# A change to a kernel

A Trainium2 kernel in raw Bass. Each change is traced through the code before it is run; then its result is given, and at the end why.

## The inputs

The reference program's inputs, by name, type and shape:

~~~text
x: float32 [8, 256, 128]
ctx_1024: float32 [8, 256, 128]
L0_attn_W_qkv: float32 [384, 128]
L0_attn_b_qkv: float32 [384]
L0_attn_W_out: float32 [128, 128]
L0_attn_b_out: float32 [128]
L0_xattn_Wq: float32 [128, 128]
L0_xattn_bq: float32 [128]
L0_xattn_Wk: float32 [128, 128]
L0_xattn_bk: float32 [128]
L0_xattn_Wv: float32 [128, 128]
L0_xattn_bv: float32 [128]
L0_ffn_scores: float32 [512, 8]
L0_ffn_expert_weights: float32 [512, 2]
L0_ffn_top_experts: int32 [512, 2]
L0_ffn_w1: float32 [128, 1024]
L0_ffn_w2: float32 [1024, 128]
L1_attn_W_qkv: float32 [384, 128]
L1_attn_b_qkv: float32 [384]
L1_xattn_Wq: float32 [128, 128]
L1_xattn_bq: float32 [128]
L1_xattn_Wk: float32 [128, 128]
L1_xattn_bk: float32 [128]
L1_xattn_Wv: float32 [128, 128]
L1_xattn_bv: float32 [128]
L1_xattn_Wo: float32 [128, 128]
L1_xattn_bo: float32 [128]
L1_ffn_routing_token: float32 [128]
L1_ffn_gamma_l: float32 [128]
L1_ffn_w1_l: float32 [64, 128]
L1_ffn_b1_l: float32 [64]
L1_ffn_w2_l: float32 [128, 64]
L1_ffn_b2_l: float32 [128]
L1_ffn_gamma_h: float32 [128]
L1_ffn_w1_h: float32 [512, 128]
L1_ffn_b1_h: float32 [512]
L1_ffn_w2_h: float32 [128, 512]
L1_ffn_b2_h: float32 [128]
~~~

## The kernel

This version passes the check below. Parts that the changes do not touch are left out, as marked.

~~~python
import concourse.bass as bass
from concourse import mybir
from contextlib import ExitStack
import numpy as np
fp32 = mybir.dt.float32
bf16 = mybir.dt.bfloat16
int32 = mybir.dt.int32
ALU = mybir.AluOpType
ACT = mybir.ActivationFunctionType
AX = mybir.AxisListType
B, S, D = 8, 256, 128
P = 128
NT = S // P
H, DH = 16, 8
HP = H // 2
ROWS = P // 2
MAXROW = ROWS - 2
UW = DH + 1
TERMS = ((0, 0), (0, 1), (0, 2), (1, 0), (1, 1), (2, 0))
STACKED = 16 * 2 * len(TERMS)
G = 4
NG = H // G
EPS = 1e-5
L = 4
FT = 4
NF = 8
NC = 5
KEFF = 144.0
TOPK = 128
JUST_BELOW = -1e-37
NEVER_ABOVE = 3e38
BLOCKS = (25, 24)
LEVEL0 = 62.0
RANKED = 5
TOP = 80.0
LN2 = float(np.log(2.0))
KV_AT = {-2: (15, 15, 15), -1: (1, 4, 7, 10, 13)}
FIRST = (0, 1, B, B + 1, B + 2)
AHEAD = 2
AHEAD_C = 3
SELF = (0, 2)
CROSS, CAUSAL, LAST = 1, 2, 3
MIDDLE = ((CROSS, 2), (CROSS, 0), (CROSS, 1), (CROSS, 3), (CAUSAL, 2), (CROSS, 4), (CROSS, 5), (CAUSAL, 3), (LAST, 2), (CAUSAL, 4),
          (CROSS, 6), (CROSS, 7), (CAUSAL, 5), (LAST, 3), (CAUSAL, 6), (CAUSAL, 0), (CAUSAL, 7), (CAUSAL, 1), (LAST, 4))
WORK = tuple((0, b) for b in range(B)) + MIDDLE + tuple((LAST, b) for b in (5, 6, 7, 0, 1))
MID_END = B + len(MIDDLE)
IS_MID = tuple(l in (CROSS, CAUSAL) for l, b in WORK)
LAST_AT = tuple(n for n in range(len(WORK)) if WORK[n][0] == LAST)
FFN_STEP = B + 10
LAST_ITEM = MID_END - 2
BUSY = {(-3, 0): 10, (-3, 5): 2, (-3, 9): 4, (-2, 0): 2, (-2, 5): 2, (-2, 9): 3, (-1, 4): 3, (-1, 10): 3,
        (0, 1): 1, (0, 2): 1, (0, 3): 1, (0, 4): 2}
def build(nc, t):
    ctx = ExitStack()
    with ctx:
        def sb(name, shape, dt=fp32):
            return ctx.enter_context(nc.sbuf_tensor(name + "_sb", shape, dt))
        def ps(name, shape, dt=fp32):
            return ctx.enter_context(nc.psum_tensor(name, shape, dt))
        def sem(name):
            return ctx.enter_context(nc.semaphore(name))
        x_all = sb("x_all", [P, B * NT, D])
        ctxT = sb("ctxT", [P, B * S])
        ident = sb("ident", [P, P])
# ... lines 65 to 80 left out
        def max_rows(s3, a):
            return stack[MAXROW::ROWS, s3, a]
# ... lines 83 to 134 left out
        def row():
            first = next(rows_free)
            return stack_free[0:B, first:first + S]
# ... lines 138 to 171 left out
        xnT_psum, xnT_ready, qk_psum, qk_ready = sem("xnT_psum"), sem("xnT_ready"), sem("qk_psum"), sem("qk_ready")
        part1_ready, rest_ready, parts_ready = sem("part1_ready"), sem("rest_ready"), sem("parts_ready")
        v_psum, v_ready = sem("v_psum"), sem("v_ready")
        bv_ready, fold_psum, bias_folded = sem("bv_ready"), sem("fold_psum"), sem("bias_folded")
        stacked, first_keys = [sem(f"stacked{i}") for i in range(3)], sem("first_keys")
        s1_psum, max_ready, maxT_psum, maxT_ready = sem("s1_psum"), sem("max_ready"), sem("maxT_psum"), sem("maxT_ready")
# ... lines 178 to 189 left out
        f_xnT_psum, f_xnT_ready, f_h_psum, f_h_ready, f_y_psum, f_wsum_ready, f_x = (
            sem("f_xnT_psum"), sem("f_xnT_ready"), sem("f_h_psum"), sem("f_h_ready"), sem("f_y_psum"), sem("f_wsum_ready"), sem("f_x"))
# ... lines 192 to 204 left out
        MANY = (0, B)
        def wait_stacked(eng, n):
            if n == 0:
                eng.wait_ge(first_keys, STACKED // 2)
            eng.wait_ge(stacked[n % 3], STACKED * (n // 3 + 1) - (STACKED // 2 if n % 3 == 0 else 0))
        def has(n, lo):
            return lo <= n < lo + B
        def layer(n):
            return WORK[n][0]
        def batch(n):
            return WORK[n][1]
        def place_of(l, b):
            return WORK.index((l, b))
        def mid(n):
            return sum(IS_MID[:n])
        def prepared(i, lo):
            if lo == 0 and i + 3 < B + AHEAD:
                return i + 3
            if lo == B and lo + AHEAD_C <= i + 3 < lo + B:
                return item(i + 3)
            return None
        def v_count(n):
            return sum(l != CROSS for l, b in WORK[:n + 1])
        def in_middle(n):
            return B + AHEAD <= n < MID_END
        def ahead(i, d):
            return [i + d] if in_middle(i + d) else []
        def at(lo, first, second):
            return second if lo else first
        def steps_of(lo):
            return range(-3, B) if lo == 0 else range(B, 2 * B)
        def item(m):
            return m if m < B else LAST_AT[m - B]
        def tiles(n):
            return slice(NT * batch(n), NT * batch(n) + NT)
        def last_tiles(b):
            return tiles(LAST_AT[b])
        def many(n):
            return n if n < B else B + LAST_AT.index(n)
        def first_bank(c):
            if H * B <= c < H * (B + 1):
                return s1_ps[2] if c % 2 else s1_ps[(mid(FFN_STEP) + 1) % 2]
            return s1_ps[c % 3]
        out_ps2 = out_ps[:, :].rearrange("p (t q) -> p t q", q=S)
        def max_column(h):
            return h // 8 * 8 + h % 2 * 4 + h // 2 % 4
        def max_head(h):
            return h ^ 1
        def up_bank(c):
            return (s1_ps if c < NC else s2_ps)[c % 2][:, :, :].rearrange("p t q -> p (t q)")
        def max_bank(n, hf):
            return (peek_bf if n == B else prep_bf)[0:DH, hf if n == B else 0, :]
        def expert_bank(k):
            return s2_ps[k % 2][:, 0, 0:D]
        def heavy_bank(b):
            return s1_ps[b % 2][:, 0, :].rearrange("p (t d) -> p t d", d=D)
        def light_bank(b):
            return (prep_ps, out_ps2)[b % 2][:, 0, :].rearrange("p (t d) -> p t d", d=D)
        def split(eng, m):
            n, u, w = m, m % 2, item(m) % 2
            eng.wait_ge(qk_ready, 2 * item(m) + 2)
            if m >= 1:
                eng.wait_ge(parts_ready, m)
            if m >= 2:
                wait_stacked(eng, m - 2)
            eng.tensor_copy(parts[:, u, :, 0, :], qkf[:, w]).then_inc(part1_ready, 1)
            eng.wait_ge(part1_ready, n + 1)
            eng.tensor_tensor(rest[:, :, :], qkf[:, w], parts[:, u, :, 0, :], ALU.subtract).then_inc(rest_ready, 1)
            eng.tensor_tensor(parts[:, u, :, 1, :], qkf[:, w], parts[:, u, :, 0, :], ALU.subtract).then_inc(rest_ready, 1)
            eng.wait_ge(rest_ready, 2 * n + 2)
            eng.tensor_tensor(parts[:, u, :, 2, :], rest[:, :, :], parts[:, u, :, 1, :], ALU.subtract).then_inc(parts_ready, 1)
            eng.wait_ge(parts_ready, n + 1)
        @block.sync
        def _(sp):
            def load_x(c):
                tiles = slice(4 * c, 4 * c + 4)
                sp.dma_start(x_all[:, tiles, :], t["x"].rearrange("b (t p) d -> p (b t) d", p=P)[:, tiles, :]).then_inc(x_in[c], 16)
            def load_b_vo(ls, landed):
                sp.dma_start(b_vo[:, ls, :, :].rearrange("p l w d -> p (l w d)"),
                             t["b_vo"][ls].rearrange("l w d -> (l w d)").partition_broadcast(P)).then_inc(landed, 16)
# ... lines 285 to 289 left out
            def fill_stack(s3):
                sp.wait_ge(stack_clear, s3 + 1)
                sp.dma_start(max_rows(s3, 1), one_rows[:, :].unsqueeze(1).broadcast_to([2, HP, S])).then_inc(filled[s3], 16)
# ... lines 293 to 335 left out
        def _(pool):
# ... lines 337 to 347 left out
            def clear_stack(s3):
                pool.memset(stack[:, s3].rearrange("p a h n -> p (a h n)").bitcast(fp32), 0.0).then_inc(stack_clear, 1)
            clear_stack(0)
            def rstd_step_(n):
                u = n % 2
                pool.wait_ge(mv_ready, NT * (n + 1))
                pool.tensor_scalar(rstd[:, u, :], mv[:, u, :, 1], EPS, None, ALU.add).then_inc(rstd_step, 1)
                pool.wait_ge(rstd_step, n + 1)
                pool.tensor_tensor(rstd[:, u, :], rstd[:, u, :], minus_half[:, 0:NT], ALU.pow).then_inc(rstd_ready, 1)
            def add_bias(m):
                n = item(m)
                l = layer(n)
                pool.wait_ge(bias_folded, 1 if l == 0 else 2)
                pool.wait_ge(xn_ready, n + 1)
                x2 = x_all[:, tiles(n), :]
                pool.tensor_tensor(x2, x2, b_vo[:, l, 1:2, :].broadcast_to([P, NT, D]), ALU.add).then_inc(biased, 1)
            def value_bias(n):
                pool.wait_ge(xn_ready, n + 1)
                x2 = x_all[:, tiles(n), :]
                pool.tensor_tensor(x2, x2, b_vo[:, CAUSAL, 0:1, :].broadcast_to([P, NT, D]), ALU.add).then_inc(value_biased, 1)
            def load_first_keys():
                pool.wait_ge(parts_ready, 1)
                for r, (jq, jk) in enumerate(TERMS):
                    pool.dma_start(stack[r::DH, 0, 1], parts[:, 0, 1, jk, :]).then_inc(first_keys, 16)
            def v_ctx_bias(b):
                if b == 0:
                    pool.wait_ge(b_rest_in, 16)
                pool.wait_ge(kv_copied, 2 * b + 2)
                pool.tensor_tensor(v_ctx[:, b], v_ctx[:, b], b_vo[:, 1, 0:1, :].broadcast_to([P, NT, D]), ALU.add).then_inc(v_ctx_ready, 1)
            def mask_of_ranks():
                pool.memset(rank_mask[:, :, :], 0.0).then_inc(mask_ready, 1)
                pool.wait_ge(mask_ready, 1)
                for k in range(NT):
                    pool.affine_select(out=rank_mask[:, k, :], in_=rank_mask[:, k, :], compare_op=ALU.is_ge, fill=JUST_BELOW,
                                       base=-k * P, pattern=[[1, S]], channel_multiplier=-1).then_inc(mask_ready, 1)
                    pool.wait_ge(mask_ready, 2 * k + 2)
                    pool.affine_select(out=rank_mask[:, k, :], in_=rank_mask[:, k, :], compare_op=ALU.not_equal, fill=NEVER_ABOVE,
                                       base=-k * P, pattern=[[1, S]], channel_multiplier=-1).then_inc(mask_ready, 1)
# ... lines 386 to 403 left out
            def light_bias_(b):
                if b == 0:
                    pool.wait_ge(d_in, 96)
                pool.wait_ge(xr_ready, b + 1)
                x2 = x_all[:, last_tiles(b), :]
                pool.tensor_tensor(x2, x2, d_b2[:, 1:2, :].broadcast_to([P, NT, D]), ALU.add).then_inc(light_bias, 1)
            def xr_last():
                b = B - 1
                pool.wait_ge(rn_ready, B)
                pool.wait_ge(xrT_psum, b - 1)
                for k in range(NT):
                    i = pool.tensor_scalar(xr[:, b % 2, k, :], x_all[:, last_tiles(b).start + k, :], z_mv[:, b, k, 0:1], xr_scale[:, b, k:k + 1],
                                           ALU.subtract, ALU.mult)
                i.then_inc(xr_ready, 1)
            def f_rstd_step():
                pool.wait_ge(f_mv_ready, FT)
                pool.tensor_scalar(f_rstd[:, :], f_mv[:, :, 1], EPS, None, ALU.add).then_inc(f_rstd_ready, 1)
                pool.wait_ge(f_rstd_ready, 1)
                pool.tensor_tensor(f_rstd[:, :], f_rstd[:, :], minus_half[:, :], ALU.pow).then_inc(f_rstd_ready, 1)
            for lo in MANY:
                if lo == B:
                    mask_of_ranks()
                    for n in range(B, MID_END):
                        rstd_step_(n)
                        if n == FFN_STEP:
                            f_rstd_step()
                        if layer(n - 1) == CAUSAL:
                            value_bias(n - 1)
                for n in range(lo, lo + B):
                    if n == 0:
                        rstd_step_(0)
                        rstd_step_(1)
                        clear_stack(1)
                        clear_stack(2)
                        load_first_keys()
                    elif 2 <= n < B or n >= B + AHEAD_C:
                        rstd_step_(item(n))
                    add_bias(n)
                    if lo == B and n >= lo + 5:
                        z_norms(n - lo - 5)
                    if lo == B and n >= lo + 6:
                        light_bias_(n - lo - 6)
                    if n not in FIRST:
# ... lines 447 to 462 left out
        def _(act):
            def exps(n, h):
                c = H * n + h
                act.wait_ge(s2_psum, c + 1)
                if c >= 8:
                    act.wait_ge(pv_psum, c // G - 1)
                act.activation(probT[:, c % 8], s2_ps[c % 2][:, :, :], ACT.Exp, scale=DH ** -0.5).then_inc(exp_ready, 1)
            def xnT_copy(n):
                bank = pv_ps[0] if in_middle(n) else prep_ps
                act.wait_ge(xnT_psum, n + 1)
                if n >= 2:
                    if layer(n - 2) == CROSS:
                        act.wait_ge(qk_psum, n - 1)
                    else:
                        act.wait_ge(v_psum, v_count(n - 2))
                act.activation(xnT[:, n % 2, :], bank[:, 0, :], ACT.Copy).then_inc(xnT_ready, 1)
            def qk_copy(n):
                act.wait_ge(qk_psum, n + 1)
                if n >= 2:
                    if IS_MID[n - 2]:
                        act.wait_ge(sc_psum, mid(n - 2) + 1)
                    else:
                        act.wait_ge(parts_ready, many(n - 2) + 1)
                if n == 0:
                    act.wait_ge(w_in, 48)
                for a in range(1 if layer(n) == CROSS else 2):
                    act.activation(qkf[:, n % 2, a, :], prep_ps[:, a, :], ACT.Identity,
                                   bias=b_qkv[:, layer(n), a:a + 1]).then_inc(qk_ready, 2 if layer(n) == CROSS else 1)
            def kv_copy(b):
                act.wait_ge(kv_psum, b + 1)
                act.activation(k_ctx[:, S * b:S * b + S], s2_ps[b % 2][:, 0, :], ACT.Identity,
                               bias=b_qkv[:, 1, 1:2]).then_inc(kv_copied, 1)
                act.activation(v_ctx[:, b].rearrange("p t d -> p (t d)"), s2_ps[b % 2][:, 1, :], ACT.Copy).then_inc(kv_copied, 1)
            def max_copy(n, hf):
                act.wait_ge(maxT_psum, 2 * n + hf + 1)
                if n >= 2:
                    act.wait_ge(max_in[(n - 2) % 3][hf], 16 * ((n - 2) // 3 + 1))
                act.activation(maxrow[:, n % 2, hf, :], max_bank(n, hf)[:, 0:S], ACT.Copy).then_inc(maxT_ready, 1)
            def place_max(n, hf):
                u, s3 = n % 2, n % 3
                act.wait_ge(maxT_ready, 2 * n + hf + 1)
                act.dma_start(max_rows(s3, 0)[:, HP // 2 * hf:HP // 2 * (hf + 1), :], maxrow[:, u, hf, :]).then_inc(max_in[s3][hf], 16)
            def u_copy(n):
                act.wait_ge(pv_psum, NG * n + NG)
                if n >= 2:
                    act.wait_ge(u_psum, n - 1)
                act.activation(uT[:, n % 2], pv_ps[0][:, :, :], ACT.Copy).then_inc(uT_ready, 1)
            def v_copy(m):
                n = item(m)
                act.wait_ge(v_psum, v_count(n))
                if m in (0, 2):
                    act.wait_ge(v_aug_ready, m + 2)
                if m >= 4:
                    act.wait_ge(pv_psum, NG * (m - 3))
                act.activation(v_aug[:, m % 4, :, :, 0:DH].rearrange("p t h d -> p (t h) d"),
                               prep_ps[:, 0, :].rearrange("p (h d) -> p h d", d=DH), ACT.Copy).then_inc(v_ready, 1)
            def v_copy_one(n):
                r = mid(n)
                act.wait_ge(v_psum, v_count(n))
                if r >= 2:
                    act.wait_ge(o1_psum, r - 1)
                act.activation(v_one[:, r % 2].rearrange("p t d -> p (t d)"), pv_ps[1][:, 0, :], ACT.Copy).then_inc(v_ready, 1)
            def v_copy_ahead(m):
                act.wait_ge(v_psum, v_count(item(m)))
                act.wait_ge(pv_psum, NG * (m - 3))
                act.activation(v_aug[:, m % 4, :, :, 0:DH].rearrange("p t h d -> p (t h) d"),
                               pv_ps[1][:, 0, :].rearrange("p (h d) -> p h d", d=DH), ACT.Copy).then_inc(v_ready, 1)
            def value_biases():
                act.wait_ge(pool_const, 4)
                act.wait_ge(w_in, 48)
                for e, l in enumerate((0, 3)):
                    act.activation(bv_cols[:, e, :], ident[:, :], ACT.Identity, bias=b_qkv[:, l, 2:3], scale=0.0).then_inc(bv_ready, 1)
            def xrT_copy(b):
                act.wait_ge(xrT_psum, b + 1)
                act.activation(xrT[:, S * b:S * b + S], prep_ps[:, 0, :], ACT.Copy).then_inc(xrT_ready, 1)
            def hidden(q, f):
                c = NC * q + f
                act.wait_ge(d_h_psum, c + 1)
                if q >= 2:
                    act.wait_ge(d_y_psum, 4 * (q - 1))
                act.activation(d_hT[:, q % 2, f, :], up_bank(c), ACT.Gelu, bias=d_b1[:, f:f + 1]).then_inc(d_h_ready, 1)
            def oT_copy(n):
                act.wait_ge(oT_psum, n + 1)
                if n >= 2:
                    act.wait_ge(y_psum, n - 1)
                act.activation(oT[:, n % 2, :], out_ps[:, 0:S], ACT.Copy).then_inc(oT_ready, 1)
            def softmax_exps(n):
                r = mid(n)
                act.wait_ge(bias_ready, r + 1)
                if r >= 2:
                    act.wait_ge(probT_psum, r - 1)
                for k in range(NT):
                    w = P if layer(n) == CAUSAL and k == 0 else S
                    act.activation(prob[:, r % 2, k, 0:w], s1_ps[r % 2][:, k, 0:w], ACT.Exp, bias=negbias[:, r % 2, k:k + 1],
                                   scale=D ** -0.5, accum_out=den[:, r % 2, k:k + 1]).then_inc(prob_ready, 1)
            def probT_copy(n):
                r = mid(n)
                w = 3 * P if layer(n) == CAUSAL else 4 * P
                act.wait_ge(probT_psum, r + 1)
                if r >= 2:
                    act.wait_ge(o1_psum, r - 1)
                act.activation(probT1[:, r % 2, 0:w], s2_ps[r % 2][:, :, :].rearrange("p t q -> p (t q)")[:, 0:w],
                               ACT.Copy).then_inc(probT_ready, 1)
            def f_xnT_copy():
                act.wait_ge(f_xnT_psum, 1)
                act.activation(f_xnT[:, :], pv_ps[1][:, :, :].rearrange("p t q -> p (t q)"), ACT.Copy).then_inc(f_xnT_ready, 1)
            def expert_gelus(first, end):
                for f in range(first, end):
                    act.wait_ge(f_h_psum, f + 1)
                    act.activation(f_hT[:, f, :], s2_ps[f % 2][:, :, :].rearrange("p t q -> p (t q)"),
                                   ACT.Gelu_apprx_tanh).then_inc(f_h_ready, 1)
            def load_ctx(part):
                half = slice(part * B * S // 2, (part + 1) * B * S // 2)
                act.dma_start(ctxT[:, half], t["ctxT"][:, half]).then_inc(ctx_in[part], 16)
            act.wait_ge(x_in[0], 16)
            load_ctx(0)
            load_ctx(1)
            for lo in MANY:
                if lo == B:
                    for i in range(B, MID_END):
                        if i > B and IS_MID[i - 1]:
                            probT_copy(i - 1)
                        if i == B:
                            u_copy(B - 1)
                        if i == FFN_STEP:
                            f_xnT_copy()
                        for n in ahead(i, 1):
                            qk_copy(n)
                        if i == B:
                            xnT_copy(B + 2)
                            oT_copy(B - 1)
                        if IS_MID[i]:
                            softmax_exps(i)
                        for n in ahead(i, 2):
                            if i != B:
                                xnT_copy(n)
                        if i == FFN_STEP + 1:
                            act.wait_ge(maxT_psum, 2 * B + 2)
                            for hf in range(2):
                                max_copy(B, hf)
                                place_max(B, hf)
                        for n in ahead(i, 1):
                            if layer(n) == CAUSAL:
                                v_copy_one(n)
                            elif layer(n) == LAST:
                                v_copy_ahead(many(n))
                        if i == FFN_STEP:
                            expert_gelus(0, NF)
                kv_done = 0 if lo == 0 else B
                for i in steps_of(lo):
                    x = prepared(i, lo)
                    for h in range(H):
                        if has(i, lo):
                            exps(i, h)
                        if h == 1 and has(i - 1, lo):
                            u_copy(i - 1)
                        if h == 3 and has(i, lo) and i != B:
                            max_copy(i, 1)
                        if h == 4 and has(i, lo) and i != B:
                            place_max(i, 1)
                        if h == 3 and x is not None:
                            xnT_copy(x)
# ... lines 625 to 641 left out
            def shift_exp(j):
                act.wait_ge(shifted_ready, j + 1)
                act.activation(e_row[:, :], shifted[:, :], ACT.Exp).then_inc(e_ready, 1)
            def branch_copies(q):
                for b in (2 * q, 2 * q + 1):
                    act.wait_ge(d_y_psum, 2 * b + 1)
                    act.activation(heavy[:, NT * b:NT * b + NT, :], heavy_bank(b), ACT.Copy).then_inc(heavy_copied, 1)
                    act.wait_ge(d_y_psum, 2 * b + 2)
                    act.activation(x_all[:, last_tiles(b), :], light_bank(b), ACT.Copy).then_inc(light_done, 1)
            def hiddens(q, chunks):
                for f in chunks:
                    hidden(q, f)
# ... lines 654 to 672 left out
        def _(dve):
            dve.memset(one_rows[:, :], 1.0).then_inc(ones_ready, 1)
            def prepare_v_aug(slots, count):
                dve.memset(v_aug[:, slots].rearrange("p s t h d -> p (s t h d)"), 0.0).then_inc(v_aug_ready, 1)
                dve.wait_ge(v_aug_ready, count + 1)
                dve.memset(v_aug[:, slots, :, :, DH:DH + 1].rearrange("p s t h d -> p (s t h) d"), 1.0).then_inc(v_aug_ready, 1)
            prepare_v_aug(slice(0, 2), 0)
            def ln_stats(n):
                u, l = n % 2, layer(n)
                if l == 0 and n % 2 == 0:
                    dve.wait_ge(x_in[n // 2], 16)
                if l == CROSS:
                    dve.wait_ge(x_ready, batch(n) + 1)
                if l == CAUSAL:
                    dve.wait_ge(x_mid, mid(place_of(CROSS, batch(n))) + 1)
                    if batch(n) < FT // NT:
                        dve.wait_ge(f_x, FT)
                if l == LAST:
                    dve.wait_ge(x_mid, mid(place_of(CAUSAL, batch(n))) + 1)
                for k in range(NT):
                    dve.bn_stats(stats[:, u, k, :], x_all[:, tiles(n).start + k, :]).then_inc(stats_ready, 1)
                for k in range(NT):
                    dve.wait_ge(stats_ready, NT * n + k + 1)
                    dve.bn_aggr(mv[:, u, k, :], stats[:, u, k, :]).then_inc(mv_ready, 1)
            def ln_apply(n):
                u = n % 2
                dve.wait_ge(rstd_ready, n + 1)
                if n >= 2:
                    dve.wait_ge(xnT_psum, n - 1)
                for k in range(NT):
                    i = dve.tensor_scalar(xn[:, u, k, :], x_all[:, tiles(n).start + k, :], mv[:, u, k, 0:1], rstd[:, u, k:k + 1],
                                          ALU.subtract, ALU.mult)
                    if k == NT - 1:
                        i.then_inc(xn_ready, 1)
            def fold_bias(e):
                bank = (out_ps[:, 0:D], prep_ps[:, 0, 0:D])[e]
                dve.wait_ge(fold_psum, e + 1)
                b_out = b_vo[:, (0, 3)[e], 1, :]
                dve.tensor_tensor(b_out, bank, b_out, ALU.add).then_inc(bias_folded, 1)
            def row_max(n, h):
                c = H * n + h
                dve.wait_ge(s1_psum, c + 1)
                if h == 0 and n >= 2:
                    dve.wait_ge(maxT_psum, 2 * (n - 1))
                dve.tensor_reduce(negmax[:, n % 2, :, max_column(max_head(h))], first_bank(c)[:, :, :], axis=AX.X, op=ALU.max,
                                  negate=True).then_inc(max_ready, 1)
            def normalise(n):
                u = n % 2
                dve.wait_ge(u_psum, n + 1)
                if n >= 2:
                    dve.wait_ge(oT_psum, n - 1)
                strips = out_ps[:, :].rearrange("p (j e) -> p j e", e=32)
                dve.reciprocal(den_inv[:, :, :], strips[:, :, DH:2 * UW:UW]).then_inc(inv_ready, 1)
                dve.wait_ge(inv_ready, n + 1)
                dve.tensor_tensor(o_tok[:, u].rearrange("p t (j s d) -> p (t j) s d", s=2, d=DH),
                                  strips[:, :, 0:2 * UW].rearrange("p j (s e) -> p j s e", e=UW)[:, :, :, 0:DH],
                                  den_inv[:, :, :].unsqueeze(3).broadcast_to([P, H, 2, DH]), ALU.mult).then_inc(o_ready, 1)
            def residual(n):
                dve.wait_ge(y_psum, n + 1)
                dve.wait_ge(biased, n + 1)
                x2 = x_all[:, tiles(item(n)), :]
                dve.tensor_tensor(x2, out_ps[:, 0:S].rearrange("p (t d) -> p t d", d=D), x2, ALU.add).then_inc(x_ready, 1)
            def softmax_bias(n):
                r = mid(n)
                sc = s1_ps[r % 2]
                dve.wait_ge(sc_psum, r + 1)
                if layer(n) == CAUSAL:
                    for k in range(NT):
                        dve.tensor_tensor(sc[:, k, k * P:(k + 1) * P], sc[:, k, k * P:(k + 1) * P], causal[:, :],
                                          ALU.add).then_inc(mask_step, 1)
                    dve.wait_ge(mask_step, NT * sum(l == CAUSAL for l, b in WORK[:n + 1]))
                    dve.tensor_reduce(negbias_raw[:, r % 2, 0:1], sc[:, 0, 0:P], axis=AX.X, op=ALU.max,
                                      negate=True).then_inc(negmax1_ready, 1)
                    dve.tensor_reduce(negbias_raw[:, r % 2, 1:2], sc[:, 1, :], axis=AX.X, op=ALU.max,
                                      negate=True).then_inc(negmax1_ready, 1)
                else:
                    dve.tensor_reduce(negbias_raw[:, r % 2, :], sc[:, :, :], axis=AX.X, op=ALU.max,
                                      negate=True).then_inc(negmax1_ready, 2)
                dve.wait_ge(negmax1_ready, 2 * (r + 1))
                if r >= 2:
                    dve.wait_ge(prob_ready, NT * (r - 1))
                dve.tensor_scalar(negbias[:, r % 2, :], negbias_raw[:, r % 2, :], D ** -0.5, None,
                                  ALU.mult).then_inc(bias_ready, 1)
            def residual_one(n):
                r, first = mid(n), tiles(n).start
                dve.wait_ge(prob_ready, NT * (r + 1))
                dve.reciprocal(den_inv1[:, r % 2, :], den[:, r % 2, :]).then_inc(inv1_ready, 1)
                dve.wait_ge(inv1_ready, r + 1)
                if layer(n) == CAUSAL:
                    dve.wait_ge(value_biased, sum(l == CAUSAL for l, b in WORK[:n + 1]))
                dve.wait_ge(o1_psum, r + 1)
                for k in range(NT):
                    i = dve.scalar_tensor_tensor(out=x_all[:, first + k, :], in0=out_ps[:, k * D:(k + 1) * D],
                                                 scalar=den_inv1[:, r % 2, k:k + 1], in1=x_all[:, first + k, :],
                                                 op0=ALU.mult, op1=ALU.add)
                i.then_inc(x_mid, 1)
            def f_norm_stats():
                dve.wait_ge(x_mid, max(mid(place_of(CROSS, b)) for b in range(FT // NT)) + 1)
                for k in range(FT):
                    dve.bn_stats(f_stats[:, k, :], x_all[:, k, :]).then_inc(f_stats_ready, 1)
                dve.wait_ge(f_stats_ready, FT)
                for k in range(FT):
                    dve.bn_aggr(f_mv[:, k, :], f_stats[:, k, :]).then_inc(f_mv_ready, 1)
            def f_apply():
                dve.wait_ge(f_rstd_ready, 2)
                for k in range(FT):
                    dve.tensor_scalar(f_xn[:, k, :], x_all[:, k, :], f_mv[:, k, 0:1], f_rstd[:, k:k + 1],
                                      ALU.subtract, ALU.mult).then_inc(f_xn_ready, 1)
                dve.wait_ge(f_in, 48)
                dve.tensor_tensor(f_wsum[:, :], f_ew[:, :, 0], f_ew[:, :, 1], ALU.add).then_inc(f_wsum_ready, 1)
            def f_residual(k):
                if k == 0:
                    dve.wait_ge(f_wsum_ready, 1)
                dve.wait_ge(f_y_psum, k + 1)
                dve.scalar_tensor_tensor(out=x_all[:, k, :], in0=expert_bank(k), scalar=f_wsum[:, k:k + 1],
                                         in1=x_all[:, k, :], op0=ALU.mult, op1=ALU.add).then_inc(f_x, 1)
            def z_norm_stats(b):
                dve.wait_ge(x_ready, B + b + 1)
                for k in range(NT):
                    dve.bn_stats(z_stats[:, b % 2, k, :], x_all[:, last_tiles(b).start + k, :]).then_inc(z_stats_ready, 1)
                for k in range(NT):
                    dve.wait_ge(z_stats_ready, NT * b + k + 1)
                    dve.bn_aggr(z_mv[:, b, k, :], z_stats[:, b % 2, k, :]).then_inc(z_mv_ready, 1)
# ... lines 796 to 821 left out
                    dve.scalar_tensor_tensor(out=rank_junk[:, :], in0=s1_ps[2][:, 0, :], scalar=s_tok[:, b, k:k + 1], in1=rank_mask[:, k, :],
                                             op0=ALU.subtract, op1=ALU.is_gt, accum_out=rank[:, k, b:b + 1]).then_inc(rank_ready, 1)
            def fold_gamma():
                dve.wait_ge(d_in, 96)
                dve.tensor_scalar(d_w1[:, 0:NC - 1, :], d_w1[:, 0:NC - 1, :], gamma[:, 0:1], D ** 0.5, ALU.mult, ALU.mult).then_inc(d_folded, 1)
                dve.tensor_scalar(d_w1[:, NC - 1, :], d_w1[:, NC - 1, :], gamma[:, 1:2], D ** 0.5, ALU.mult, ALU.mult).then_inc(d_folded, 1)
                dve.memset(ones[:, :], 1.0).then_inc(s_row_ready, 1)
                dve.memset(k_inv[:, :], 1.0 / KEFF).then_inc(s_row_ready, 1)
                dve.memset(level[:, 0:1], S / KEFF * float(np.exp(LEVEL0))).then_inc(chain, 1)
            for lo in MANY:
                if lo == B:
                    fold_gamma()
                    for i in range(B, MID_END):
                        if i == B:
                            normalise(B - 1)
                        for n in ahead(i, 2):
                            if n > B + AHEAD:
                                ln_apply(n)
                        if IS_MID[i]:
                            softmax_bias(i)
                        if i > B and IS_MID[i - 1] and i - 1 != LAST_ITEM:
                            residual_one(i - 1)
                        for n in ahead(i, 3):
                            ln_stats(n)
                        if i == FFN_STEP:
                            for h in range(H // 2):
                                row_max(B, h)
                            for k in range(FT):
                                row_max(B, H // 2 + 2 * k)
                                row_max(B, H // 2 + 2 * k + 1)
                                f_residual(k)
                        if layer(i) == LAST and i != MID_END - 1:
                            split(dve, many(i))
                        if i == B:
                            residual(B - 1)
                        if i == FFN_STEP - 3:
                            f_norm_stats()
                        if i == FFN_STEP - 2:
                            f_apply()
                for i in steps_of(lo):
                    x = prepared(i, lo)
                    for h in range(H):
                        ln = x if lo else i + 3
                        if h == at(lo, 0, 1) and ln is not None and ln != 1:
                            ln_stats(ln)
                            if ln == 0:
                                ln_stats(1)
                        if has(i + 1, lo):
                            row_max(i + 1, h)
                        if (i, h) == (B, 0):
                            residual_one(LAST_ITEM)
                        if (i, h) == (B, 2):
                            split(dve, B + 2)
                        if h == 2 and ln is not None and ln != 1:
                            ln_apply(ln)
                            if ln == 0:
                                ln_apply(1)
                        if h == 3 and i == -3:
                            prepare_v_aug(slice(2, 4), 2)
                        if h == 4 and has(i - 1, lo):
                            normalise(i - 1)
                        if (i, h) == (-3, 9):
                            split(dve, 0)
                            fold_bias(0)
                        if (i, h) == (-2, 9):
                            split(dve, 1)
                        if (i, h) == (B - 1, 9) and lo == 0:
# ... lines 889 to 916 left out
            def reshift():
                dve.tensor_scalar(shifted[:, :], s_row[:, :], shift[:, 0:1], TOP, ALU.subtract, ALU.min).then_inc(shifted_ready, 1)
# ... lines 919 to 983 left out
        def _(pe):
            pe.wait_ge(pool_const, 4)
            def stay_busy(count):
                for _ in range(count):
                    pe.matmul(pv_ps[0][:, 0, 0:P], ident[:, :], ident[:, :], start=True, stop=True)
            def xn_transpose(n):
                u = n % 2
                bank = pv_ps[0] if in_middle(n) else prep_ps
                pe.wait_ge(xn_ready, n + 1)
                for k in range(NT):
                    i = pe.transpose(bank[:, 0, k * P:(k + 1) * P], xn[:, u, k, :], ident[:, :])
                i.then_inc(xnT_psum, 1)
            def qk_project(n):
                u, l = n % 2, layer(n)
                pe.wait_ge(xnT_ready, n + 1)
                if n == 0:
                    pe.wait_ge(w_in, 48)
                i = pe.matmul(prep_ps[:, 0, :], w_att[:, l, 0, :], xnT[:, u, :], start=True, stop=True)
                if l == 1:
                    i.then_inc(qk_psum, 1)
                    return
                pe.matmul(prep_ps[:, 1, :], w_att[:, l, 1, :], xnT[:, u, :] if l in SELF else ctxT[:, S * batch(n):S * batch(n) + S],
                          start=True, stop=True).then_inc(qk_psum, 1)
# ... lines 1007 to 1019 left out
            def v_project(n):
                u, l = n % 2, layer(n)
                bank = pv_ps[1] if in_middle(n) else prep_ps
                for k in range(NT):
                    src = xnT[:, u, k * P:(k + 1) * P] if l in SELF else ctxT[:, S * batch(n) + k * P:S * batch(n) + (k + 1) * P]
                    i = pe.matmul(bank[:, 0, k * D:(k + 1) * D], src, w_att[:, l, 2, :], start=True, stop=True)
                i.then_inc(v_psum, 1)
            def fold_matmul(e):
                bank = (out_ps[:, 0:D], prep_ps[:, 0, 0:D])[e]
                pe.wait_ge(bv_ready, 2)
                pe.matmul(bank, bv_cols[:, e, :], w_att[:, (0, 3)[e], 3, :], start=True, stop=True).then_inc(fold_psum, 1)
            def max_transpose(n, hf):
                pe.wait_ge(max_ready, H * n + 8 * hf + 8)
                for k in range(NT):
                    i = pe.transpose(max_bank(n, hf)[:, k * P:(k + 1) * P], negmax[:, n % 2, k, 8 * hf:8 * hf + 8], ident_bf[:, :])
                i.then_inc(maxT_psum, 1)
            def scores(n, h, k):
                c, s3 = H * n + h, n % 3
# ... lines 1038 to 1069 left out
            def weighted_sum(n, g):
                pe.wait_ge(exp_ready, H * n + G * (g + 1))
                if g == 0:
                    pe.wait_ge(v_ready, v_count(item(n)))
                    if n >= 1:
                        pe.wait_ge(uT_ready, n)
# ... lines 1076 to 1083 left out
            def u_transpose(n):
                pe.wait_ge(uT_ready, n + 1)
                if n >= 1:
                    pe.wait_ge(x_ready, n)
                if n == B:
                    pe.wait_ge(x_mid, 2 * B)
                for k in range(NT):
                    for hf in range(2):
                        c = (2 * k + hf) * P
                        i = pe.transpose(out_ps[:, c:c + P], uT[:, n % 2, hf, k * P:(k + 1) * P], ident[:, :])
                i.then_inc(u_psum, 1)
            def o_transpose(n):
                pe.wait_ge(o_ready, n + 1)
                for k in range(NT):
                    i = pe.transpose(out_ps[:, k * P:(k + 1) * P], o_tok[:, n % 2, k, :], ident[:, :])
                i.then_inc(oT_psum, 1)
            def xr_transpose(b):
                pe.wait_ge(xr_ready, b + 1)
                for k in range(NT):
                    i = pe.transpose(prep_ps[:, 0, k * P:(k + 1) * P], xr[:, b % 2, k, :], ident[:, :])
                i.then_inc(xrT_psum, 1)
            def out_project(n):
                pe.wait_ge(oT_ready, n + 1)
                for k in range(NT):
                    i = pe.matmul(out_ps[:, k * D:(k + 1) * D], oT[:, n % 2, k * P:(k + 1) * P], w_att[:, layer(item(n)), 3, :],
                                  start=True, stop=True)
                i.then_inc(y_psum, 1)
# ... lines 1111 to 1119 left out
            def rank_transpose():
                pe.wait_ge(rank_ready, NT * B)
                for k in range(NT):
                    i = pe.transpose(s1_ps[2][0:B, 1, k * P:(k + 1) * P], rank[:, k, :], ident[:, :])
                i.then_inc(rank_psum, 1)
            def up(q, chunks=range(NC)):
                for f in chunks:
                    c = NC * q + f
                    if c >= 2:
                        pe.wait_ge(d_h_ready, c - 1)
                    pe.matmul(up_bank(c), d_w1[:, f, :], xrT[:, 2 * S * q:2 * S * (q + 1)],
                              start=True, stop=True).then_inc(d_h_psum, 1)
            def peek_scores(j):
                if j == 0:
                    wait_stacked(pe, B)
                else:
                    pe.wait_ge(max_ready, H * B + 2 * j)
                for k in range(NT):
                    for h in (2 * j, 2 * j + 1):
                        scores_for_max(B, h, k)
            def scores_one(n):
                r, u = mid(n), n % 2
                pe.wait_ge(qk_ready, 2 * n + 2)
                if r >= 2:
                    pe.wait_ge(prob_ready, NT * (r - 1))
                for k in range(NT):
                    w = P if layer(n) == CAUSAL and k == 0 else S
                    keys = k_ctx[:, S * batch(n):S * batch(n) + S] if layer(n) == CROSS else qkf[:, u, 1, 0:w]
                    i = pe.matmul(s1_ps[r % 2][:, k, 0:w], qkf[:, u, 0, k * P:(k + 1) * P], keys, start=True, stop=True)
                i.then_inc(sc_psum, 1)
            def prob_tiles(n):
                tiles = [(0, 0), (1, 0), (1, 1)] if layer(n) == CAUSAL else [(0, 0), (1, 0), (1, 1), (0, 1)]
                return [(q, k, c * P) for c, (q, k) in enumerate(tiles)]
            def prob_transpose(n):
                r = mid(n)
                pe.wait_ge(prob_ready, NT * (r + 1))
                if r >= 2:
                    pe.wait_ge(probT_ready, r - 1)
                if n == FFN_STEP:
                    pe.wait_ge(f_x, FT)
                bank = s2_ps[r % 2][:, :, :].rearrange("p t q -> p (t q)")
                for q, k, c in prob_tiles(n):
                    i = pe.transpose(bank[:, c:c + P], prob[:, r % 2, q, k * P:(k + 1) * P], ident[:, :])
                i.then_inc(probT_psum, 1)
            def weighted_sum_one(n):
# ... lines 1165 to 1168 left out
                else:
                    pe.wait_ge(v_ready, v_count(n))
                if r >= 1:
                    pe.wait_ge(x_mid, r)
# ... lines 1173 to 1178 left out
            def expert_transpose():
                pe.wait_ge(f_xn_ready, FT)
                pe.wait_ge(v_ready, v_count(FFN_STEP))
                for k in range(FT):
                    i = pe.transpose(pv_ps[1][:, k // 2, (k % 2) * P:(k % 2 + 1) * P], f_xn[:, k, :], ident[:, :])
                i.then_inc(f_xnT_psum, 1)
            def expert_ready():
                pe.wait_ge(f_in, 48)
                pe.wait_ge(probT_ready, mid(FFN_STEP))
            def expert_up(f):
                if f >= 2:
                    pe.wait_ge(f_h_ready, f - 1)
                pe.matmul(s2_ps[f % 2][:, :, :].rearrange("p t q -> p (t q)"), f_w1[:, f, :], f_xnT[:, :],
                          start=True, stop=True).then_inc(f_h_psum, 1)
# ... lines 1193 to 1200 left out
                i.then_inc(f_y_psum, 1)
            for lo in MANY:
                if lo == B:
                    for i in range(B, MID_END):
                        if i == B:
                            weighted_sum(B - 1, 3)
                            pe.wait_ge(max_ready, H * B)
                        if i == FFN_STEP + 1:
                            pe.wait_ge(max_ready, H * (B + 1))
                        if IS_MID[i]:
                            scores_one(i)
                        if i == B:
                            u_transpose(B - 1)
                        if i == B + 1:
                            pe.wait_ge(exp_ready, H * B)
                        if i > B and IS_MID[i - 1]:
                            prob_transpose(i - 1)
                        if i == FFN_STEP:
                            expert_transpose()
                        for n in ahead(i, 1):
                            pe.wait_ge(qk_ready, 2 * n)
                            qk_project(n)
                        if i == FFN_STEP + 1:
                            for hf in range(2):
                                max_transpose(B, hf)
                        for n in ahead(i, 2):
                            pe.wait_ge(xnT_ready, n)
                            xn_transpose(n)
                        if i == B:
                            o_transpose(B - 1)
                            out_project(B - 1)
                        if i == B + 1:
                            pe.wait_ge(x_ready, B)
                        if i > B and IS_MID[i - 1] and i - 1 != LAST_ITEM:
                            weighted_sum_one(i - 1)
                        for n in ahead(i, 1):
                            if layer(n) != CROSS:
                                pe.wait_ge(v_ready, v_count(n - 1))
                                if i == FFN_STEP + 1:
                                    pe.wait_ge(maxT_ready, 2 * B + 2)
                                v_project(n)
                        if i == FFN_STEP:
                            pe.wait_ge(f_xnT_ready, 1)
                            expert_ready()
                            for f in range(NF):
                                expert_up(f)
                                if f % 2:
                                    peek_scores(f // 2)
                            for k in range(FT):
                                peek_scores(NF // 2 + k)
                                expert_down(k)
                prep_free = (qk_ready, 2 * MID_END) if lo else None
                kv_done = 0 if lo == 0 else B
                for i in steps_of(lo):
                    x = prepared(i, lo)
                    if i == B:
                        pe.wait_ge(probT_ready, 2 * B - 1)
                        pe.wait_ge(prob_ready, NT * (2 * B - 1))
                        pe.wait_ge(xnT_ready, MID_END)
                        pe.wait_ge(v_ready, v_count(MID_END - 1))
                    if x == B:
                        pe.wait_ge(w_rest_in, 16)
# ... lines 1263 to 1318 left out
            def weight_transpose():
                pe.wait_ge(weight_ready, 1)
                for k in range(NT):
                    i = pe.transpose(pv_ps[1][:, 0, k * B:(k + 1) * B], weight[:, k * P:(k + 1) * P], ident[0:B, 0:B])
                i.then_inc(w_psum, 1)
# ... lines 1324 to 1342 left out
            def s_rows():
                pe.wait_ge(s_tok_ready, B)
                pe.wait_ge(uT_ready, 2 * B)
                for k in range(NT):
                    i = pe.transpose(pv_ps[0][0:B, 0, k * P:(k + 1) * P], s_tok[:, :, k], ident[:, :])
                i.then_inc(s_row_psum, 1)
# ... lines 1349 to 1382 left out
    def pad(a, axis):
        return np.concatenate([a, np.zeros(a.shape[:axis] + (P - a.shape[axis],) + a.shape[axis + 1:], a.dtype)], axis)
# ... lines 1385 to 1413 left out
def kernel(**inputs):
# ... lines 1415 to 1418 left out
    dram = {k: nc.dram_tensor(k, a.shape, mybir.dt.from_np(a.dtype), kind="ExternalInput").ap() for k, a in arrays.items()}
    dram["out"] = nc.dram_tensor("out", (B, S, D), fp32, kind="ExternalOutput").ap()
# ... lines 1421 to 1424 left out
~~~

## The check

Each version is built for the chip and then run in the instruction-level simulator with its race detector on. The run must end, and the outputs must be finite and agree with the reference within bounds. A version can fail by a data race, a semaphore race, a deadlock, NaN or inf, wrong values, a read of memory that it has not written, or a refusal by the build. The simulator fills memory that was never written with NaN and refuses most reads of bytes that still belong to an earlier tile.

## Change 1, to the kernel above

~~~diff
--- before.py
+++ after.py
@@ -40,13 +40,13 @@
 AHEAD_C = 3
 SELF = (0, 2)
 CROSS, CAUSAL, LAST = 1, 2, 3
-MIDDLE = ((CROSS, 2), (CROSS, 0), (CROSS, 1), (CROSS, 3), (CAUSAL, 2), (CROSS, 4), (CROSS, 5), (CAUSAL, 3), (LAST, 2), (CAUSAL, 4),
-          (CROSS, 6), (CROSS, 7), (CAUSAL, 5), (LAST, 3), (CAUSAL, 6), (CAUSAL, 0), (CAUSAL, 7), (CAUSAL, 1), (LAST, 4))
+MIDDLE = ((CROSS, 2), (CROSS, 0), (CROSS, 1), (CROSS, 3), (CROSS, 4), (CAUSAL, 2), (CROSS, 5), (CROSS, 6), (CROSS, 7), (CAUSAL, 3),
+          (LAST, 2), (CAUSAL, 4), (CAUSAL, 5), (CAUSAL, 6), (LAST, 3), (CAUSAL, 7), (CAUSAL, 0), (CAUSAL, 1), (LAST, 4))
 WORK = tuple((0, b) for b in range(B)) + MIDDLE + tuple((LAST, b) for b in (5, 6, 7, 0, 1))
 MID_END = B + len(MIDDLE)
 IS_MID = tuple(l in (CROSS, CAUSAL) for l, b in WORK)
 LAST_AT = tuple(n for n in range(len(WORK)) if WORK[n][0] == LAST)
-FFN_STEP = B + 10
+FFN_STEP = B + 12
 LAST_ITEM = MID_END - 2
 BUSY = {(-3, 0): 10, (-3, 5): 2, (-3, 9): 4, (-2, 0): 2, (-2, 5): 2, (-2, 9): 3, (-1, 4): 3, (-1, 10): 3,
         (0, 1): 1, (0, 2): 1, (0, 3): 1, (0, 4): 2}
@@ -425,10 +425,11 @@
                     mask_of_ranks()
                     for n in range(B, MID_END):
                         rstd_step_(n)
-                        if n == FFN_STEP:
+                        if n == FFN_STEP + 1:
                             f_rstd_step()
-                        if layer(n - 1) == CAUSAL:
-                            value_bias(n - 1)
+                        if layer(n - 2) == CAUSAL:
+                            value_bias(n - 2)
+                    value_bias(LAST_ITEM)
                 for n in range(lo, lo + B):
                     if n == 0:
                         rstd_step_(0)
@@ -580,6 +581,10 @@
             for lo in MANY:
                 if lo == B:
                     for i in range(B, MID_END):
+                        if i == FFN_STEP + 1:
+                            act.wait_ge(maxT_psum, 2 * B + 2)
+                            for hf in range(2):
+                                max_copy(B, hf)
                         if i > B and IS_MID[i - 1]:
                             probT_copy(i - 1)
                         if i == B:
@@ -589,23 +594,19 @@
                         for n in ahead(i, 1):
                             qk_copy(n)
                         if i == B:
-                            xnT_copy(B + 2)
                             oT_copy(B - 1)
                         if IS_MID[i]:
                             softmax_exps(i)
-                        for n in ahead(i, 2):
-                            if i != B:
-                                xnT_copy(n)
-                        if i == FFN_STEP + 1:
-                            act.wait_ge(maxT_psum, 2 * B + 2)
-                            for hf in range(2):
-                                max_copy(B, hf)
-                                place_max(B, hf)
                         for n in ahead(i, 1):
                             if layer(n) == CAUSAL:
                                 v_copy_one(n)
                             elif layer(n) == LAST:
                                 v_copy_ahead(many(n))
+                        for n in ahead(i, 2):
+                            xnT_copy(n)
+                        if i == FFN_STEP + 1:
+                            for hf in range(2):
+                                place_max(B, hf)
                         if i == FFN_STEP:
                             expert_gelus(0, NF)
                 kv_done = 0 if lo == 0 else B
@@ -834,26 +835,25 @@
                     for i in range(B, MID_END):
                         if i == B:
                             normalise(B - 1)
+                        if IS_MID[i]:
+                            softmax_bias(i)
                         for n in ahead(i, 2):
                             if n > B + AHEAD:
                                 ln_apply(n)
-                        if IS_MID[i]:
-                            softmax_bias(i)
+                        if layer(i) == LAST and i != MID_END - 1:
+                            split(dve, many(i))
+                        if i == B:
+                            residual(B - 1)
                         if i > B and IS_MID[i - 1] and i - 1 != LAST_ITEM:
                             residual_one(i - 1)
-                        for n in ahead(i, 3):
-                            ln_stats(n)
                         if i == FFN_STEP:
                             for h in range(H // 2):
                                 row_max(B, h)
                             for k in range(FT):
                                 row_max(B, H // 2 + 2 * k)
                                 row_max(B, H // 2 + 2 * k + 1)
-                                f_residual(k)
-                        if layer(i) == LAST and i != MID_END - 1:
-                            split(dve, many(i))
-                        if i == B:
-                            residual(B - 1)
+                        for n in (ahead(i, 3) if i == B else []) + ahead(i, 4):
+                            ln_stats(n)
                         if i == FFN_STEP - 3:
                             f_norm_stats()
                         if i == FFN_STEP - 2:
@@ -870,7 +870,7 @@
                             row_max(i + 1, h)
                         if (i, h) == (B, 0):
                             residual_one(LAST_ITEM)
-                        if (i, h) == (B, 2):
+                        if (i, h) == (B, 6):
                             split(dve, B + 2)
                         if h == 2 and ln is not None and ln != 1:
                             ln_apply(ln)
@@ -1132,6 +1132,7 @@
             def peek_scores(j):
                 if j == 0:
                     wait_stacked(pe, B)
+                    pe.wait_ge(v_ready, v_count(FFN_STEP + 1))
                 else:
                     pe.wait_ge(max_ready, H * B + 2 * j)
                 for k in range(NT):
@@ -1213,6 +1214,9 @@
                             u_transpose(B - 1)
                         if i == B + 1:
                             pe.wait_ge(exp_ready, H * B)
+                        if i == FFN_STEP + 1:
+                            for hf in range(2):
+                                max_transpose(B, hf)
                         if i > B and IS_MID[i - 1]:
                             prob_transpose(i - 1)
                         if i == FFN_STEP:
@@ -1220,12 +1224,6 @@
                         for n in ahead(i, 1):
                             pe.wait_ge(qk_ready, 2 * n)
                             qk_project(n)
-                        if i == FFN_STEP + 1:
-                            for hf in range(2):
-                                max_transpose(B, hf)
-                        for n in ahead(i, 2):
-                            pe.wait_ge(xnT_ready, n)
-                            xn_transpose(n)
                         if i == B:
                             o_transpose(B - 1)
                             out_project(B - 1)
@@ -1236,9 +1234,14 @@
                         for n in ahead(i, 1):
                             if layer(n) != CROSS:
                                 pe.wait_ge(v_ready, v_count(n - 1))
+                                if i == FFN_STEP:
+                                    pe.wait_ge(f_xnT_ready, 1)
                                 if i == FFN_STEP + 1:
                                     pe.wait_ge(maxT_ready, 2 * B + 2)
                                 v_project(n)
+                        for n in ahead(i, 2):
+                            pe.wait_ge(xnT_ready, n)
+                            xn_transpose(n)
                         if i == FFN_STEP:
                             pe.wait_ge(f_xnT_ready, 1)
                             expert_ready()
~~~

### Trace

1. The diff, hunk by hunk.
 - Constants: `MIDDLE` is reordered and `FFN_STEP` goes from `B + 10` to `B + 12`. This moves `mid`, `v_count`, `first_bank` and every bank parity.
 - Pool: `f_rstd_step` moves to `n == FFN_STEP + 1`. `value_bias` lags by two, and a final `value_bias(LAST_ITEM)` is added. Touches x_all, f_rstd and value_biased.
 - ACT: `max_copy(B, hf)` moves to the front of trip FFN_STEP+1. `xnT_copy` moves after the v copies and `place_max` goes last. Touches maxrow, xnT, pv_ps and peek_bf.
 - DVE middle loop: `softmax_bias` comes before `ln_apply`, and `split` and `residual` come earlier. `ln_stats` runs four ahead, and the `f_residual(k)` call is deleted. Touches x_all, stats, mv, f_x and expert_bank (s2_ps).
 - DVE tail: `split(dve, B + 2)` moves from h 2 to h 6.
 - PE: `peek_scores(0)` gains a `v_ready` wait, and `max_transpose` moves before `prob_transpose`. `v_project` gains an `f_xnT_ready` wait at FFN_STEP, and `xn_transpose` moves after `v_project`.

2. New table with B=8: 8 X2, 9 X0, 10 X1, 11 X3, 12 X4, 13 C2, 14 X5, 15 X6, 16 X7, 17 C3, 18 L2, 19 C4, 20 C5, 21 C6, 22 L3, 23 C7, 24 C0, 25 C1, 26 L4, then 27 to 31. All 16 cross and causal items are present, so mid(27)=16=2B. FFN_STEP=20, mid(20)=11, LAST_ITEM=25 (C1). LAST_AT=(18,22,26,27,...,31). `first_bank` for item B now gives s1_ps[2] and s1_ps[12%2=0], while `scores_one(20)` uses s1_ps[1]. `scores_one(21)` uses s1_ps[0], behind `pe.wait_ge(max_ready, H * (B + 1))`. The banks are disjoint.

3. Pool. Can rstd stall? `rstd_step_(21)` needs mv_ready 44, from `ln_stats(21)` on DVE in trip 17. In that trip the new `ln_stats` line stands above `f_norm_stats()` (i == 17), so both counts come. `f_rstd_step` follows at n=21, and `f_apply` in trip 18 waits f_rstd_ready 2. Nothing between them on Pool needs trip 18: value_bias(17) at n=19 waits xn_ready 18, from `ln_apply(17)` in trip 15. The last value_bias(25) waits xn_ready 26, from trip 23. The count of value_biased reaches 8 in item order, which matches `residual_one`.

4. DVE `ln_stats` four ahead. Does it overwrite mv or stats too early? Trip 8: items 11 and 12 are computed. `ln_apply(10)` and `ln_stats(10)` ran at step 7 of the first part, since `ln = i + 3` gives 10. Trip 9: `ln_apply(11)`, then `residual_one(8)`, then `ln_stats(13)`. The write to mv[:,1] comes after the apply that reads it, and Pool read mv before its rstd_ready increment. ln_stats(13) is C2 and waits x_mid mid(8)+1 = 1, which `residual_one(8)` gave just above. Trip 14: `ln_stats(18)` (L2) waits x_mid mid(13)+1 = 6, given by `residual_one(13)` in the same trip, earlier. Trip 18: `ln_stats(22)` (L3) waits x_mid 10, given by residual_one(17) likewise. All of these can be met.

5. Does PE's later `xn_transpose` hold the chain? Trip 9: `qk_project(10)` waits xnT_ready 11. `xn_transpose(10)` and `xnT_copy(10)` both stand in trip 8 through `ahead(8, 2) = [10]`, so the removed `xnT_copy(B + 2)` is covered. ACT reaches it after `softmax_exps(8)`, which needs only bias_ready from `softmax_bias(8)` and sc_psum from `scores_one(8)`. pv_ps[0] is free because `u_transpose(7)` waited uT_ready 8 before. For a middle trip 13, PE runs qk_project(14) on xnT from trip 12; `xn_transpose(15)` waits xnT_ready 15, from ACT trip 12. This closes.

6. PE trip 20. `expert_transpose` waits v_ready v_count(20)=13, from ACT trip 19, and f_xn_ready 4 from trip 18. `v_project(21)` writes pv_ps[1] after `f_xnT_ready` 1, so f_xnT's source has been read first. `peek_scores(0)` waits v_ready v_count(21)=14. `v_copy_one(21)` stands in ACT trip 20 before `expert_gelus`, and its o1_psum 11 comes from `weighted_sum_one(19)` (mid 10), which precedes the wait on PE. `softmax_exps(20)`, ahead of it on ACT, needs `softmax_bias(20)`, now first in DVE's trip. There is no cycle here.

7. The deleted call. `f_residual(k)` held the printed increment of f_x: `dve.scalar_tensor_tensor(out=x_all[:, k, :], in0=expert_bank(k), ...).then_inc(f_x, 1)`. Before the change it ran for k 0..3 and gave f_x = 4 = FT. Does another call take over? The inserted lines of every hunk hold no `f_residual`. The unprinted DVE lines are unchanged, and the call adds in place to x_all, so a hidden second set would have doubled the feed-forward output in the version that passes. The hunk header `-834,26 +835,25` also shows one net line lost there, and the following hunk starts at 870 on both sides. So f_x stays at 0.

8. Who waits on f_x? On DVE, in trip 20, `for n in ... ahead(i, 4)` gives n=24, which is C0: layer CAUSAL, batch 0 < FT // NT = 2. `ln_stats(24)` runs `dve.wait_ge(x_mid, mid(9) + 1)` = 2, which is met, then `dve.wait_ge(f_x, FT)`, meaning 4 against 0. DVE stops there for ever. On PE, in trip 21, `prob_transpose(20)` has `if n == FFN_STEP: pe.wait_ge(f_x, FT)`, again 4 against 0. No printed path can raise it.

9. Could PE stop sooner? `expert_down` is partly left out, so whether it waits on f_x before it reuses s2_ps[k % 2] is not shown. Either way the kernel ends stuck: if it waits, PE stops inside trip 20 and DVE's row_max starves; if it does not, steps 8's waits stop both. ACT then stops in the following trips for want of probT_psum and bias_ready.

10. Remaining places. In trip 21, `max_transpose` comes before `prob_transpose`; ACT does max_copy first there, so the orders match, but PE reaches this only after `max_ready` 144. ACT's `place_max` waits maxT_ready 18, issued above it. `split(dve, B + 2)` at h 6 writes parts for item 26; its readers are in unprinted lines, and it lies beyond the stall.

11. Weighing. The reordered chain up to trip 20 closes on printed waits, and no unordered access was found before it. The missing `f_residual` leaves f_x at 0 against waits for 4 on two engines, on every schedule. The forecast is a hang in the middle section; the wrong x_all rows that a missing feed-forward would give never reach an output.

Verdict before the run: it deadlocks (chance of passing: 3 in 100).

### Result

The version deadlocked.

~~~text
DeadlockException: Deadlock detected!
simulate(): machine quiescent with 51 timeline(s) still parked — deadlock:
  core 0 I-1647: parked on SemWait { wait: SyncWait { sync_type: semaphore, id: 143, ant_name: Some("maxT_psum"), wait_mode: sem_ge_imm, wait_value: Some(18), wait_reg: None }, receive_overhead_ns: 4 }
  core 0 I-196: parked on SemWait { wait: SyncWait { sync_type: semaphore, id: 131, ant_name: Some("parts_ready"), wait_mode: sem_ge_imm, wait_value: Some(10), wait_reg: None }, receive_overhead_ns: 0 }
  core 0 I-3203: parked on SemWait { wait: SyncWait { sync_type: semaphore, id: 141, ant_name: Some("s1_psum"), wait_mode: sem_ge_imm, wait_value: Some(143), wait_reg: None }, receive_overhead_ns: 7 }
  core 0 I-559: parked on SemWait { wait: SyncWait { sync_type: semaphore, id: 121, ant_name: Some("mv_ready"), wait_mode: sem_ge_imm, wait_value: Some(50), wait_reg: None }, receive_overhead_ns: 35 }
[cut]
~~~

## Trying a fix

Step 7 names the fault. DVE's wait for `s1_psum` 143 is `row_max(B, 14)`, step 9's first branch: PE likely stopped in `expert_down(2)`. `maxT_psum` 18, `mv_ready` 50 and `parts_ready` 10 follow. The list is cut. `f_residual(k)` must return inside the loop.

~~~diff
--- before.py
+++ after.py
@@ -853,4 +853,5 @@
                                 row_max(B, H // 2 + 2 * k)
                                 row_max(B, H // 2 + 2 * k + 1)
+                                f_residual(k)
                         for n in (ahead(i, 3) if i == B else []) + ahead(i, 4):
                             ln_stats(n)
~~~

Each `f_residual(k)` follows the maxima that release `peek_scores` and frees its `expert_bank(k)`, so f_x reaches 4 before `ln_stats(24)` on DVE and `prob_transpose(20)` on PE. Pool's lagged `value_bias` and the early `max_transpose` close on printed waits. The risk is whatever the stall hid after trip 20: the tail with `split(dve, B + 2)` at h 6, whose readers are left out. Chance of passing: 86 in 100.

The patched version passed the check.

The pass confirms that the lost call was the fault and that nothing after trip 20 stalls, `split(dve, B + 2)` at h 6 included; the patched version was not run on a chip. The patch cures the fault and keeps the rest of the reorder, giving up only the deletion; the waits inside `f_residual(k)` are those that the kernel had before the change. That PE stopped in `expert_down(2)` rests on left-out lines and stays likely. No other printed place needs mending.

## Why change 1 failed

The deciding rule is in the code: a wait that no increment can meet never ends. Before the change, `f_residual(k)` ran after each pair of maxima, draining `expert_bank(k)` into `x_all` and raising `f_x`. Even without the unseen wait, `pe.wait_ge(f_x, FT)` in `prob_transpose(20)` could not pass, so a chip would hang too.

The trace in hindsight. The forecast was right. Step 7 decided it, by finding the deleted increment of `f_x`.

Step 1 is false in "This moves `mid`, `v_count`, `first_bank` and every bank parity": `mid(FFN_STEP) + 1` goes from 10 to 12, so `first_bank` keeps its banks, and `mid(n)` is unchanged for n from 8 to 16.

Step 8 is false in "DVE stops there for ever": DVE stopped earlier in trip 20, in `row_max(B, 14)`, before `ln_stats(24)`.

Step 9 is false in "ACT then stops in the following trips for want of probT_psum and bias_ready": the parked wait is for `maxT_psum`, likely ACT's at the front of trip 21, ahead of both.

Step 9 left open whether `expert_down` waits on `f_x`, as its lines are partly left out. The first run favours its first branch, where "PE stops inside trip 20 and DVE's row_max starves". The patched version's pass bears out step 7 but does not show that left-out wait.

To carry over. When a reorder moves many calls, match every removed call with an inserted one, and for any left unmatched list the semaphores it raises, all waits on them, and the reads of what it wrote.
